# A change to a kernel

A Trainium2 kernel in Tile for eight cores. Each change is traced through the code before it is run; then its result is given, and at the end why.

## The inputs

From the reference program:

~~~python
kernel_name = 'mk_macaron_d1_jaxref_r4_acb5e0'
_drawn_inputs = setup_float32
def setup_float32(seed: int=0):
    np.random.seed(seed)
    _w = jnp.asarray
    def _L0_attn_setup():
        import jax, jax.numpy as jnp
        import numpy as np
        B, S, D, H = (2, 512, 256, 16)
        DK = D // H
        NEG = -65504.0
        key = jax.random.key(0)
        ks = jax.random.split(key, 5)
        scale = 1.0 / np.sqrt(D)
        return {'x': jax.random.normal(ks[0], (B, S, D), dtype=jnp.float32), 'W_q': jax.random.normal(ks[1], (D, D), dtype=jnp.float32) * scale, 'W_k': jax.random.normal(ks[2], (D, D), dtype=jnp.float32) * scale, 'W_v': jax.random.normal(ks[3], (D, D), dtype=jnp.float32) * scale, 'W_o': jax.random.normal(ks[4], (D, D), dtype=jnp.float32) * scale}
    _L0_attn_in = _L0_attn_setup()
    def _L0_ffn_setup():
        import jax, jax.numpy as jnp
        import numpy as np
        B, S, D = (4, 1024, 256)
        H = 1024
        RH = 256
        E = 16
        K = 2
        NS = 1
        def _swiglu(x, w1, w2, w3):
            return jax.nn.silu(x @ w1) * (x @ w2) @ w3
        key = jax.random.key(0)
        ks = jax.random.split(key, 9)
        s = 0.02
        return {'x': jax.random.normal(ks[0], (B, S, D), dtype=jnp.float32), 'router_w': jax.random.normal(ks[1], (D, E), dtype=jnp.float32) * s, 'expert_bias': jnp.zeros((E,), dtype=jnp.float32), 'shared_w1': jax.random.normal(ks[2], (NS, D, H), dtype=jnp.float32) * s, 'shared_w2': jax.random.normal(ks[3], (NS, D, H), dtype=jnp.float32) * s, 'shared_w3': jax.random.normal(ks[4], (NS, H, D), dtype=jnp.float32) * s, 'routed_w1': jax.random.normal(ks[5], (E, D, RH), dtype=jnp.float32) * s, 'routed_w2': jax.random.normal(ks[6], (E, D, RH), dtype=jnp.float32) * s, 'routed_w3': jax.random.normal(ks[7], (E, RH, D), dtype=jnp.float32) * s}
    _L0_ffn_in = _L0_ffn_setup()
    _d = {'L0_attn_x': _L0_attn_in['x'], 'L0_attn_W_q': _L0_attn_in['W_q'], 'L0_attn_W_k': _L0_attn_in['W_k'], 'L0_attn_W_v': _L0_attn_in['W_v'], 'L0_attn_W_o': _L0_attn_in['W_o'], 'L0_ffn_router_w': _L0_ffn_in['router_w'], 'L0_ffn_expert_bias': _L0_ffn_in['expert_bias'], 'L0_ffn_shared_w1': _L0_ffn_in['shared_w1'], 'L0_ffn_shared_w2': _L0_ffn_in['shared_w2'], 'L0_ffn_shared_w3': _L0_ffn_in['shared_w3'], 'L0_ffn_routed_w1': _L0_ffn_in['routed_w1'], 'L0_ffn_routed_w2': _L0_ffn_in['routed_w2'], 'L0_ffn_routed_w3': _L0_ffn_in['routed_w3']}
    _x0 = _d['L0_attn_x']
    _d['L0_attn_x'] = jax.random.normal(jax.random.fold_in(jax.random.key(0), 1), (8, 512, 256), dtype=_x0.dtype)
    del _x0
    return _d
def setup_float32(seed=0):
    import zlib
    import numpy as np
    out = dict(_drawn_inputs(seed))
    spreads = {'L0_ffn_expert_bias': (0.0, 0.54)}
    factors = {'L0_ffn_router_w': 5.86,
     'L0_ffn_routed_w1': 4.339,
     'L0_ffn_routed_w2': 4.295,
     'L0_ffn_routed_w3': 4.292}
    for name, (base, spread) in spreads.items():
        noise = np.random.default_rng([zlib.crc32(name.encode()), seed]).standard_normal(out[name].shape)
        drawn = base * np.exp(spread * noise) if base else spread * noise
        out[name] = jnp.asarray(drawn.astype(out[name].dtype))
    for name, factor in factors.items():
        out[name] = (out[name] * factor).astype(out[name].dtype)
    return out
def setup_inputs():
    return {k: jnp.asarray(v).astype(jnp.bfloat16) for k, v in setup_float32(0).items()}
~~~

## The kernel

This version passes the check below.

~~~python
import numpy as np
import concourse.bass as bass
import concourse.tile as tile
from concourse import mybir
F32 = mybir.dt.float32
BF = mybir.dt.bfloat16
FH = mybir.dt.float16
I32 = mybir.dt.int32
U32 = mybir.dt.uint32
ACT = mybir.ActivationFunctionType
ALU = mybir.AluOpType
AX = mybir.AxisListType
PSUM = bass.MemoryType.PSUM
def input_shard_spec():
    return {"L0_attn_x": (("core_a", "core_b", "hbm"), None, None)}
class K:
    pass
def layernorm(k, x):
    nc = k.nc
    st = k.small.tile([128, 4, 6], F32, name="bnst")
    mv = k.small.tile([128, 4, 2], F32, name="bnmv")
    for t in range(4):
        nc.vector.bn_stats(st[:, t], x[:, t])
        nc.vector.bn_aggr(mv[:, t], st[:, t])
    rstd = k.small.tile([128, 4], F32, name="rstd")
    nc.vector.tensor_scalar(rstd[:], mv[:, :, 1], 1e-5, None, op0=ALU.add)
    nc.gpsimd.tensor_tensor(rstd[:], rstd[:], k.mhalf[:, 0:4], op=ALU.pow)
    xn = k.work.tile([128, 4, 256], F32, name="xn")
    for t in range(4):
        nc.vector.tensor_scalar(xn[:, t], x[:, t], mv[:, t, 0:1], rstd[:, t : t + 1], op0=ALU.subtract, op1=ALU.mult)
    return xn, mv
def transpose_x(k, xn, low):
    nc = k.nc
    xT = k.work.tile([128, 2, 512], FH, name="xT")
    xL = k.work.tile([128, 2, 512], FH, name="xL") if low else None
    for d in range(2):
        ps = k.ps_m.tile([128, 512], F32, name="tp", tag="m")
        for t in range(4):
            nc.tensor.transpose(ps[:, t * 128 : (t + 1) * 128], xn[:, t, d * 128 : (d + 1) * 128], k.id32[:])
        nc.scalar.activation(xT[:, d], ps[:], ACT.Copy)
        if low:
            nc.vector.tensor_tensor(xL[:, d], ps[:], xT[:, d], op=ALU.subtract)
    return xT, xL
LIGHT = 64
NWIDE = 6
def ffn(k, x, ins, last=False, hook=None):
    nc, tc = k.nc, k.tc
    xn, mv = layernorm(k, x)
    warm = k.small.tile([1, 1], F32, name="warm")
    nc.scalar.activation(warm[:], mv[0:1, 0, 1:2], ACT.Silu)
    xT, xL = transpose_x(k, xn, True)
    xh = k.work.tile([128, 4, 256], FH, name="xh")
    nc.gpsimd.tensor_copy(xh[:], xn[:])
    y = k.ps_y.tile([128, 4, 256], F32, name="y")
    def up_half(w1, w2, g, pool=False, h=None):
        h1 = k.ps_h.tile([128, 512], F32, name="h1")
        h3 = k.ps_h.tile([128, 512], F32, name="h3")
        for d in range(2):
            nc.tensor.matmul(h1[:], w1(d), xT[:, d], start=(d == 0), stop=(d == 1))
        for d in range(2):
            nc.tensor.matmul(h3[:], w2(d), xT[:, d], start=(d == 0), stop=(d == 1))
        s = k.hs.tile([128, 512], FH, name="s")
        nc.scalar.activation(s[:], h1[:], ACT.Silu)
        if g is not None:
            s2 = k.hs.tile([128, 512], FH, name="s2")
            nc.vector.tensor_tensor(s2[:], s[:], g, op=ALU.mult)
            s = s2
        if h is None:
            h = k.hs.tile([128, 512], FH, name="h")
        if pool:
            u = k.hs.tile([128, 512], FH, name="u")
            nc.scalar.activation(u[:], h3[:], ACT.Copy)
            nc.gpsimd.tensor_tensor(h[:], u[:], s[:], op=ALU.mult)
        else:
            nc.vector.tensor_tensor(h[:], h3[:], s[:], op=ALU.mult)
        return h
    def down_half(h, w3, first=False, final=False):
        for t in range(4):
            nc.tensor.matmul(y[:, t], h[:, t * 128 : (t + 1) * 128], w3, start=(first and t % 2 == 0), stop=final,
                             skip_group_check=True)
    def shared_up(j, **kw):
        return up_half(lambda d: k.sw1[:, d, j * 128 : (j + 1) * 128], lambda d: k.sw2[:, d, j * 128 : (j + 1) * 128], None, **kw)
    def shared(j, first=False, pool=False):
        down_half(shared_up(j, pool=pool), k.sw3[:, j], first=first)
    lg = k.ps_m.tile([128, 4, 16], F32, name="lg", tag="m")
    for t in range(4):
        for i, (src, d) in enumerate(((xT, 0), (xT, 1), (xL, 0), (xL, 1))):
            nc.tensor.matmul(lg[:, t], src[:, d, t * 128 : (t + 1) * 128], k.rwb[:, d], start=(i == 0), stop=(i == 3))
    th = k.small.tile([128, 4, 16], F32, name="th")
    nc.scalar.activation(th[:], lg[:], ACT.Tanh, scale=0.5)
    sel = k.small.tile([128, 4, 16], F32, name="sel")
    nc.vector.scalar_tensor_tensor(sel[:], th[:], 0.5, k.bias[:], op0=ALU.mult, op1=ALU.add)
    m8 = k.small.tile([128, 4, 8], F32, name="m8")
    i8 = k.small.tile([128, 4, 8], U32, name="i8")
    for t in range(4):
        nc.vector.max_with_indices(m8[:, t], i8[:, t], sel[:, t])
    oh = k.small.tile([128, 2, 4, 16], FH, name="oh")
    nc.vector.tensor_tensor(oh[:], k.iota16[:].unsqueeze(1).unsqueeze(1).to_broadcast([128, 2, 4, 16]),
                            i8[:, :, 0:2].rearrange("p t c -> p c t").unsqueeze(3).to_broadcast([128, 2, 4, 16]), op=ALU.is_equal)
    ohs = k.small.tile([128, 4, 16], FH, name="ohs")
    nc.vector.tensor_tensor(ohs[:], oh[:, 0], oh[:, 1], op=ALU.add)
    cps = k.ps_m.tile([16, 32], F32, name="cps", tag="m")
    for t in range(4):
        nc.tensor.matmul(cps[:, 0:16], k.onesh[:, 0:16], ohs[:, t], start=(t == 0), stop=(t == 3))
    for t in range(4):
        nc.tensor.matmul(cps[:, 16:17], ohs[:, t], k.onesh[:, 0:1], start=(t == 0), stop=(t == 3))
    cnt = cps[:, 0:17]
    key = k.small.tile([16, 17], F32, name="key")
    nc.vector.tensor_scalar(key[:], cnt, LIGHT + 0.5, 64.0, op0=ALU.is_gt, op1=ALU.mult)
    nc.vector.scalar_tensor_tensor(key[:], key[:], -32.0, cnt, op0=ALU.add, op1=ALU.mult)
    nc.vector.tensor_tensor(key[:], key[:], k.iota17[:], op=ALU.subtract)
    gt = k.small.tile([16, 16], F32, name="gt")
    nc.vector.tensor_scalar(gt[:], key[:, 0:16], key[:, 16:17], None, op0=ALU.is_gt)
    slot = k.small.tile([16, 1], F32, name="slot")
    nc.vector.tensor_reduce(slot[:], gt[:], axis=AX.X, op=ALU.add)
    perm = k.small.tile([16, 16], FH, name="perm")
    nc.vector.tensor_scalar(perm[:], k.iota16[0:16, :], slot[:], None, op0=ALU.is_equal)
    ewl = k.small.tile([16, 3], FH, name="ewl")
    lt = k.small.tile([16, 1], F32, name="lt")
    nc.vector.tensor_scalar(lt[:], cnt[:, 16:17], LIGHT + 0.5, None, op0=ALU.is_lt)
    nc.vector.tensor_scalar(ewl[:, 0:1], cnt[:, 16:17], LIGHT + 0.5, None, op0=ALU.is_gt)
    nc.vector.scalar_tensor_tensor(ewl[:, 1:2], cnt[:, 16:17], 0.5, lt[:], op0=ALU.is_gt, op1=ALU.mult)
    eps_ = k.ps_m.tile([1, 32], F32, name="eps", tag="m")
    nc.tensor.matmul(eps_[:, 0:16], k.pidxh[0:16, :], perm[:], start=True, stop=True)
    nc.tensor.matmul(eps_[:, 16:18], k.onesh[0:16, 0:1], ewl[:, 0:2], start=True, stop=True)
    eid = k.small.tile([1, 32], I32, name="eid")
    nc.vector.tensor_copy(eid[:, 0:18], eps_[:, 0:18])
    rr = k.small.tile([1, 2], F32, name="rr")
    more = k.small.tile([1, 1], F32, name="more")
    nc.vector.tensor_scalar(more[:], eps_[:, 17:18], 8.5, None, op0=ALU.is_gt)
    nc.vector.tensor_scalar(rr[:, 0:1], eps_[:, 17:18], -1.0, 16.0, op0=ALU.mult, op1=ALU.add)
    nc.vector.tensor_scalar(rr[:, 0:1], rr[:, 0:1], 2.0, -float(NWIDE), op0=ALU.max, op1=ALU.add)
    nc.vector.tensor_scalar(rr[:, 1:2], eps_[:, 16:17], -1.0, 8.0, op0=ALU.mult, op1=ALU.add)
    nc.vector.tensor_scalar(rr[:], rr[:], more[:], None, op0=ALU.mult)
    nc.vector.tensor_scalar(eid[:, 18:19], rr[:, 0:1], float(NWIDE), None, op0=ALU.add)
    nc.vector.tensor_tensor(eid[:, 19:20], rr[:, 1:2], eps_[:, 16:17], op=ALU.add)
    nc.vector.tensor_tensor(eid[:, 20:21], eid[:, 18:19], eid[:, 19:20], op=ALU.is_lt)
    ew = {}
    for grp in ((12, 13, 14, 15), (0,), (8, 9, 10, 11), (1,), (2,), (3,), (4,), (5,)):
        rs = {}
        for names in (("routed_w1", "routed_w2"), ("routed_w3",)):
            for i in grp:
                if i not in rs:
                    rs[i] = nc.sync.value_load(eid[0:1, i : i + 1], min_val=0, max_val=15)
                for nm in names:
                    w = k.ew.tile([128, 2, 256], BF, name=f"e{nm}{i}")
                    nc.sync.dma_start(out=w[:], in_=ins["L0_ffn_" + nm][bass.ds(rs[i], 1)].rearrange("e (k p) h -> p (e k) h", p=128))
                    ew.setdefault(i, []).append(w)
    sg = k.small.tile([128, 4, 16], F32, name="sg")
    nc.gpsimd.tensor_scalar(sg[:], th[:], 0.5, 0.5, op0=ALU.mult, op1=ALU.add)
    gate = k.small.tile([128, 4, 16], FH, name="gate")
    nc.vector.tensor_tensor(gate[:], ohs[:], sg[:], op=ALU.mult)
    rk = k.ps_m.tile([128, 4, 16], F32, name="rk", tag="m")
    for t in range(4):
        for u in range(t):
            nc.tensor.matmul(rk[:, t], k.ones128[:], ohs[:, u], start=(u == 0), stop=False)
        nc.tensor.matmul(rk[:, t], k.tri[:], ohs[:, t], start=(t == 0), stop=True)
    rank = k.small.tile([128, 4, 16], FH, name="rank")
    nc.vector.tensor_tensor(rank[:], rk[:], ohs[:], op=ALU.mult)
    gT = k.work.tile([16, 512], FH, name="gT")
    rT = k.work.tile([16, 512], FH, name="rT")
    gps = k.ps_m.tile([16, 2, 512], FH, name="gps", tag="m")
    for c, src in enumerate((gate, rank)):
        for t in range(4):
            nc.tensor.transpose(gps[:, c, t * 128 : (t + 1) * 128], src[:, t], k.idh[:])
    nc.scalar.activation(gT[:], gps[:, 0], ACT.Copy)
    nc.vector.tensor_copy(rT[:], gps[:, 1])
    perml = k.small.tile([16, 16], FH, name="perml")
    nc.vector.tensor_scalar(perml[:], perm[:], lt[:], None, op0=ALU.mult)
    sps = k.ps_m.tile([128, 2, 4, 16], F32, name="sps", tag="m")
    for t in range(4):
        nc.tensor.matmul(sps[:, 0, t], rT[:, t * 128 : (t + 1) * 128], perm[:], start=True, stop=True)
        nc.tensor.matmul(sps[:, 1, t], gT[:, t * 128 : (t + 1) * 128], perml[:], start=True, stop=True)
    srt = k.small.tile([128, 2, 4, 16], FH, name="srt")
    nc.vector.tensor_copy(srt[:], sps[:])
    def expert(i):
        dense(ew[i], perm[:, i : i + 1])
    def dense(ws, pc):
        w1, w2, w3 = ws
        gp = k.ps_m.tile([128, 512], F32, name="gp", tag="m")
        nc.tensor.matmul(gp[:], pc.to_broadcast([16, 128]), gT[:], start=True, stop=True)
        g = k.hs.tile([128, 512], FH, name="g")
        nc.scalar.activation(g[:], gp[:], ACT.Copy)
        for j in range(2):
            h = up_half(lambda d: w1[:, d, j * 128 : (j + 1) * 128], lambda d: w2[:, d, j * 128 : (j + 1) * 128], g[:])
            down_half(h, w3[:, j])
    def lights(lo, n):
        st = {}
        L = LIGHT
        def pick():
            st["P"] = P = k.lt.tile([128, 4, 4, L], FH, name="P")
            st["G"] = G = k.lt.tile([128, 4, 4, L], FH, name="G")
            sh = [128, 4, n, L]
            nc.vector.tensor_tensor(P[:, :, 0:n], srt[:, 0, :, lo : lo + n].unsqueeze(3).to_broadcast(sh),
                                    k.iotaL[:].unsqueeze(1).unsqueeze(1).to_broadcast(sh), op=ALU.is_equal)
            nc.gpsimd.tensor_tensor(G[:, :, 0:n], P[:, :, 0:n], srt[:, 1, :, lo : lo + n].unsqueeze(3).to_broadcast(sh), op=ALU.mult)
        def gather():
            xg = k.ps_m.tile([128, 2, 4 * L], F32, name="xg", tag="m")
            for d in range(2):
                for t in range(4):
                    nc.tensor.matmul(xg[:, d, 0 : n * L], xh[:, t, d * 128 : (d + 1) * 128],
                                     st["P"][:, t, 0:n].rearrange("p e s -> p (e s)"), start=(t == 0), stop=(t == 3))
            st["xg"] = xs = k.lt.tile([128, 2, 4, L], FH, name="xs")
            nc.vector.tensor_copy(xs[:, :, 0:n].rearrange("p d e s -> p d (e s)"), xg[:, :, 0 : n * L])
        def flip():
            gt_ = k.ps_m.tile([128, 2, 512], FH, name="gt_", tag="m")
            for pr in range(n // 2):
                for t in range(4):
                    nc.tensor.transpose(gt_[:, pr, t * 128 : (t + 1) * 128],
                                        st["G"][:, t, pr * 2 : pr * 2 + 2].rearrange("p e s -> p (e s)"), k.idh[:])
            st["GT"] = GT = k.lt.tile([128, 2, 512], FH, name="GT")
            nc.scalar.activation(GT[:, 0 : n // 2], gt_[:, 0 : n // 2], ACT.Copy)
        def up():
            xs = st["xg"]
            h1 = k.ps_h.tile([128, 2, 4, L], F32, name="h1")
            h3 = k.ps_h.tile([128, 2, 4, L], F32, name="h3")
            for wi, h in ((0, h1), (1, h3)):
                for j in range(2):
                    for e in range(n):
                        for d in range(2):
                            nc.tensor.matmul(h[:, j, e], ew[lo + e][wi][:, d, j * 128 : (j + 1) * 128], xs[:, d, e],
                                             start=(d == 0), stop=(d == 1))
            s = k.hs.tile([128, 2, 4, L], FH, name="s")
            nc.scalar.activation(s[:, :, 0:n], h1[:, :, 0:n], ACT.Silu)
            st["h"] = h = k.hs.tile([128, 2, 4, L], FH, name="h")
            nc.vector.tensor_tensor(h[:, :, 0:n], h3[:, :, 0:n], s[:, :, 0:n], op=ALU.mult)
        def down():
            yy = k.ps_m.tile([128, 2, 256], F32, name="yy", tag="m")
            for pr in range(n // 2):
                for j in range(2):
                    for e in range(2):
                        nc.tensor.matmul(yy[e * L : (e + 1) * L, pr], st["h"][:, j, pr * 2 + e], ew[lo + pr * 2 + e][2][:, j],
                                         start=(j == 0), stop=(j == 1), skip_group_check=True)
            st["ys"] = ys = k.lt.tile([128, 2, 256], FH, name="ys")
            nc.vector.tensor_copy(ys[:, 0 : n // 2], yy[:, 0 : n // 2])
        def combine():
            for pr in range(n // 2):
                for t in range(4):
                    nc.tensor.matmul(y[:, t], st["GT"][:, pr, t * 128 : (t + 1) * 128], st["ys"][:, pr], start=False, stop=False,
                                     skip_group_check=True)
        return [pick, gather, flip, up, down, combine]
    for j in range(4):
        shared(j, first=(j == 0), pool=True)
    nwide = nc.values_load(eid[0:1, 16:17], min_val=0, max_val=16)
    rare = nc.values_load(eid[0:1, 20:21], min_val=0, max_val=1)
    la = lights(12, 4)
    lb = lights(8, 4)
    pick, gather, flip, up, down, combine = range(6)
    la[pick]()
    la[gather]()
    lb[pick]()
    lb[gather]()
    shared(4)
    la[flip]()
    lb[flip]()
    shared(5)
    la[up]()
    shared(6)
    la[down]()
    expert(0)
    la[combine]()
    lb[up]()
    if hook:
        hook()
    lb[down]()
    expert(1)
    lb[combine]()
    h7 = k.work.tile([128, 512], FH, name="h7")
    shared_up(7, h=h7)
    def wide(i):
        if i < NWIDE:
            with tc.If(nwide > i):
                expert(i)
                wide(i + 1)
    wide(2)
    with tc.If(rare > 0):
        lo = nc.values_load(eid[0:1, 18:19], min_val=2, max_val=15)
        hi = nc.values_load(eid[0:1, 19:20], min_val=0, max_val=15)
        with tc.For_i(lo, hi) as i:
            r = nc.sync.value_load(eid[0:1, bass.ds(i, 1)], min_val=0, max_val=15)
            ws = []
            for nm in ("routed_w1", "routed_w2", "routed_w3"):
                w = k.rare.tile([128, 2, 256], BF, name="r" + nm)
                nc.sync.dma_start(out=w[:], in_=ins["L0_ffn_" + nm][bass.ds(r, 1)].rearrange("e (k p) h -> p (e k) h", p=128))
                ws.append(w)
            pc = k.rare.tile([16, 1], FH, name="pc")
            nc.vector.tensor_copy(pc[:], perm[:, bass.ds(i, 1)])
            dense(ws, pc[:])
    down_half(h7, k.sw3[:, 7], final=True)
    if last:
        xo = k.work.tile([128, 4, 256], BF, name="xo")
    else:
        xo = k.res.tile([128, 4, 256], F32, name="xr")
    for t in range(4):
        nc.vector.scalar_tensor_tensor(xo[:, t], y[:, t], 0.5, x[:, t], op0=ALU.mult, op1=ALU.add)
    return xo
def attention(k, x):
    nc, tc = k.nc, k.tc
    xn, mv = layernorm(k, x)
    warm = k.small.tile([1, 1], F32, name="warm")
    nc.scalar.activation(warm[:], mv[0:1, 0, 0:1], ACT.Exp, scale=0.0)
    xT, _ = transpose_x(k, xn, False)
    qT = k.att.tile([128, 4, 512], FH, name="qT")
    kT = k.att.tile([128, 4, 512], FH, name="kT")
    qsq = k.att.tile([128, 4, 512], BF, name="qsq")
    ksq = k.att.tile([128, 4, 512], BF, name="ksq")
    def proj(g):
        for dst, w in ((qT, k.wq), (kT, k.wk)):
            ps = k.ps_m.tile([128, 512], F32, name="qk", tag="m")
            for d in range(2):
                nc.tensor.matmul(ps[:], w[:, d, g].rearrange("p j c -> p (j c)"), xT[:, d], start=(d == 0), stop=(d == 1))
            if dst is kT:
                nc.vector.tensor_scalar(dst[:, g], ps[:], k.c16[:], None, op0=ALU.add)
            elif g == 0:
                nc.scalar.activation(dst[:, g], ps[:], ACT.Copy)
            else:
                nc.vector.tensor_copy(dst[:, g], ps[:])
        nc.gpsimd.tensor_tensor(qsq[:, g], qT[:, g], qT[:, g], op=ALU.mult)
        nc.vector.tensor_tensor(ksq[:, g], kT[:, g], kT[:, g], op=ALU.mult)
    def units(b):
        u = []
        for gi in range(2):
            u.append([(jj, 0, gi, 0) for jj in range(2)])
            u.append([(jj, c0, gi, kt) for c0, kt in ((0, 1), (384, 3)) for jj in range(2)])
        u.append([(jj, gi * 256, gi, 2) for gi in range(2) for jj in range(2)])
        return u
    def diag(p, i):
        if i in (0, 2):
            return p[:, :, 0:128]
        if i in (1, 3):
            return p[:].rearrange("p j (s c) -> p j s c", s=4)[:, :, 0:4:3, :]
        return p[:].rearrange("p j (s c) -> p j s c", s=2)[:, :, :, 0:128]
    def scores(b, items, p):
        sp = k.ps_s.tile([128, 2, 512], F32, name="sp")
        for jj, c0, gi, kt in items:
            q0, g, j = kt * 128, b // 2 * 2 + gi, b % 2 * 2 + jj
            nc.tensor.matmul(sp[:, jj, c0 : c0 + 512 - q0], kT[32 * j : 32 * j + 32, g, q0 : q0 + 128],
                             qT[32 * j : 32 * j + 32, g, q0:], start=True, stop=True)
        nc.scalar.activation(p[:], sp[:], ACT.Exp, scale=0.25)
    v = k.v
    proj(0)
    first = [k.att.tile([128, 2, 512], BF, name=f"p{i}") for i in range(5)]
    for i, it in enumerate(units(0)):
        if i < 3:
            proj(i + 1)
        scores(0, it, first[i])
    nps = k.ps_m.tile([128, 2, 64], F32, name="nps", tag="m")
    for c, sq in enumerate((qsq, ksq)):
        for g in range(4):
            for t in range(4):
                i = g * 4 + t
                nc.tensor.matmul(nps[:, c, i * 4 : i * 4 + 4], sq[:, g, t * 128 : (t + 1) * 128], k.blk4[:], start=True, stop=True)
    nmx = k.small.tile([128, 2], F32, name="nmx")
    nc.vector.tensor_reduce(nmx[:], nps[:], axis=AX.X, op=ALU.max)
    nrow = k.ps_m.tile([1, 2, 128], F32, name="nrow", tag="m")
    for c in range(2):
        nc.tensor.matmul(nrow[:, c], nmx[:, c : c + 1], k.id32[:], start=True, stop=True)
    n2 = k.small.tile([1, 2], F32, name="n2")
    nc.vector.tensor_reduce(n2[:], nrow[:], axis=AX.X, op=ALU.max)
    nf = k.small.tile([1, 1], F32, name="nf")
    nc.vector.tensor_tensor(nf[:], n2[:, 0:1], n2[:, 1:2], op=ALU.mult)
    ni = k.small.tile([1, 1], I32, name="ni")
    nc.vector.tensor_scalar(ni[:], nf[:], 57600.0, None, op0=ALU.is_le)
    for t in range(4):
        ps = k.ps_m.tile([128, 256], F32, name="vp", tag="m")
        for d in range(2):
            nc.tensor.matmul(ps[:], xT[:, d, t * 128 : (t + 1) * 128], k.wv[:, d], start=(d == 0), stop=(d == 1))
        nc.vector.tensor_copy(v[:, t, :, 0:16], ps[:].rearrange("p (h c) -> p h c", h=16))
    safe = nc.values_load(ni[0:1, 0:1], min_val=0, max_val=1)
    with tc.If(safe == 0):
        mexp = k.att.tile([128, 4, 4, 4, 32], BF, name="mexp")
        nc.gpsimd.memset(mexp[:], 0.0)
        for t in range(4):
            n = (t + 1) * 128
            for g in range(4):
                for jp in range(2):
                    sp = k.ps_s.tile([128, 2, 512], F32, name="sp")
                    for jj in range(2):
                        nc.tensor.matmul(sp[:, jj, t * 128 : n], k.idb[:], k.cmask[:], start=True, stop=False)
                    for jj in range(2):
                        j = jp * 2 + jj
                        nc.tensor.matmul(sp[:, jj, t * 128 : n], qT[32 * j : 32 * j + 32, g, t * 128 : n],
                                         kT[32 * j : 32 * j + 32, g, t * 128 : n], start=False, stop=True)
                        if t:
                            nc.tensor.matmul(sp[:, jj, : t * 128], qT[32 * j : 32 * j + 32, g, t * 128 : n],
                                             kT[32 * j : 32 * j + 32, g, : t * 128], start=True, stop=True)
                    nc.vector.tensor_reduce(mexp[:, t, g, jp * 2 : jp * 2 + 2, 16], sp[:, :, :n], axis=AX.X, op=ALU.max, negate=True)
        for g in range(4):
            ps = k.ps_m.tile([128, 512], F32, name="mT", tag="m")
            for t in range(4):
                nc.tensor.matmul(ps[:, t * 128 : (t + 1) * 128], mexp[:, t, g].rearrange("p j c -> p (j c)"), k.idb[:], start=True, stop=True)
            nc.vector.tensor_tensor(qT[:, g], ps[:], qT[:, g], op=ALU.add)
        for i, it in enumerate(units(0)):
            scores(0, it, first[i])
    osb = k.att.tile([128, 4, 256], FH, name="osb")
    oT = k.att.tile([128, 2, 512], FH, name="oT")
    for b in range(4):
        o = k.ps_y.tile([128, 4, 2, 2, 17], F32, name="o")
        nc.tensor.matmul(o[:].rearrange("p t i j c -> p (t i j c)"), k.zero[:, 0:128], k.zero[:], start=True, stop=False, skip_group_check=True)
        for i, it in enumerate(units(b)):
            if b == 0:
                p = first[i]
            else:
                p = k.pp.tile([128, 2, 512], BF, name="p")
                scores(b, it, p)
            m = diag(p, i)
            sh = list(m.shape)
            tri = k.tri[:].unsqueeze(1)
            if len(sh) == 4:
                tri = tri.unsqueeze(1)
            nc.vector.tensor_tensor(m, m, tri.to_broadcast(sh), op=ALU.mult)
            for jj, c0, gi, kt in it:
                h = (b // 2 * 2 + gi) * 4 + b % 2 * 2 + jj
                for t in range(kt, 4):
                    c = c0 + (t - kt) * 128
                    nc.tensor.matmul(o[:, t, gi, jj], p[:, jj, c : c + 128], v[:, kt, h, 0:17], start=False, stop=(i == 4),
                                     skip_group_check=True)
        rl = k.small.tile([128, 4, 2, 2], F32, name="rl")
        nc.vector.reciprocal(rl[:], o[:, :, :, :, 16])
        for gi in range(2):
            h = (b // 2 * 2 + gi) * 4 + b % 2 * 2
            nc.vector.tensor_tensor(osb[:, :, h * 16 : h * 16 + 32].rearrange("p t (j c) -> p t j c", j=2), o[:, :, gi, :, 0:16],
                                    rl[:, :, gi].unsqueeze(3).to_broadcast([128, 4, 2, 16]), op=ALU.mult)
        if b % 2:
            d = b // 2
            ps = k.ps_m.tile([128, 512], FH, name="ot", tag="m")
            for t in range(4):
                nc.tensor.transpose(ps[:, t * 128 : (t + 1) * 128], osb[:, t, d * 128 : (d + 1) * 128], k.idh[:])
            nc.vector.tensor_copy(oT[:, d], ps[:])
    xo = k.res.tile([128, 4, 256], F32, name="xr")
    for t in range(4):
        ps = k.ps_m.tile([128, 256], F32, name="op", tag="m")
        for d in range(2):
            nc.tensor.matmul(ps[:], oT[:, d, t * 128 : (t + 1) * 128], k.wo[:, d], start=(d == 0), stop=(d == 1))
        nc.vector.tensor_tensor(xo[:, t], ps[:], x[:, t], op=ALU.add)
    return xo
def setup(k, ins):
    nc = k.nc
    c = k.const
    k.x0 = c.tile([128, 4, 256], BF, name="x0")
    for t in range(4):
        q = nc.sync if t < 2 else nc.scalar
        q.dma_start(out=k.x0[:, t], in_=ins["L0_attn_x"][0, t * 128 : (t + 1) * 128])
    k.rwb = rwb = c.tile([128, 2, 16], BF, name="rwb")
    nc.scalar.dma_start(out=rwb[:], in_=ins["L0_ffn_router_w"][:, :].rearrange("(k p) e -> p k e", p=128))
    bb = c.tile([128, 16], BF, name="bb")
    nc.scalar.dma_start(out=bb[:], in_=ins["L0_ffn_expert_bias"][:].unsqueeze(0).to_broadcast([128, 16]))
    k.sw1 = c.tile([128, 2, 1024], BF, name="sw1")
    nc.sync.dma_start(out=k.sw1[:], in_=ins["L0_ffn_shared_w1"][0].rearrange("(k p) h -> p k h", p=128))
    k.sw2 = c.tile([128, 2, 1024], BF, name="sw2")
    nc.sync.dma_start(out=k.sw2[:], in_=ins["L0_ffn_shared_w2"][0].rearrange("(k p) h -> p k h", p=128))
    k.sw3 = c.tile([128, 8, 256], BF, name="sw3")
    nc.sync.dma_start(out=k.sw3[:], in_=ins["L0_ffn_shared_w3"][0].rearrange("(j p) d -> p j d", p=128))
    k.wraw = c.tile([128, 4, 2, 256], BF, name="wraw")
    for i, nm in enumerate(("L0_attn_W_q", "L0_attn_W_k", "L0_attn_W_v", "L0_attn_W_o")):
        nc.scalar.dma_start(out=k.wraw[:, i], in_=ins[nm][:, :].rearrange("(k p) d -> p k d", p=128))
    idi = c.tile([128, 128], F32, name="idi")
    nc.vector.memset(idi[:], 1.0)
    k.id32 = c.tile([128, 128], F32, name="id32")
    nc.gpsimd.affine_select(k.id32[:], idi[:], pattern=[[1, 128]], compare_op=ALU.is_equal, fill=0.0, base=0, channel_multiplier=-1)
    k.mhalf = c.tile([128, 4], F32, name="mhalf")
    nc.vector.memset(k.mhalf[:], -0.5)
    k.idh = c.tile([128, 128], FH, name="idh")
    nc.vector.tensor_copy(k.idh[:], k.id32[:])
    k.iota17 = c.tile([16, 17], F32, name="iota17")
    k.iota16 = c.tile([128, 16], F32, name="iota16")
    nc.gpsimd.iota(k.iota16[:], pattern=[[1, 16]], base=0, channel_multiplier=0, allow_small_or_imprecise_dtypes=True)
    pi = c.tile([128, 1], I32, name="pi")
    nc.gpsimd.iota(pi[:], pattern=[[1, 1]], base=0, channel_multiplier=1)
    k.pidxh = c.tile([128, 1], FH, name="pidxh")
    nc.vector.tensor_copy(k.pidxh[:], pi[:])
    nc.vector.tensor_copy(k.iota17[:, 0:16], k.iota16[0:16, :])
    nc.vector.tensor_copy(k.iota17[:, 16:17], pi[0:16, :])
    k.onesh = c.tile([128, 32], FH, name="onesh")
    nc.vector.memset(k.onesh[:], 1.0)
    k.ones128 = c.tile([128, 128], FH, name="ones128")
    nc.vector.memset(k.ones128[:], 1.0)
    k.bias = c.tile([128, 4, 16], F32, name="bias")
    nc.vector.tensor_scalar(k.bias[:], bb[:].unsqueeze(1).to_broadcast([128, 4, 16]), 0.5, None, op0=ALU.add)
    k.tri = c.tile([128, 128], BF, name="tri")
    nc.gpsimd.affine_select(k.tri[:], idi[:], pattern=[[1, 128]], compare_op=ALU.is_ge, fill=0.0, base=0, channel_multiplier=-1)
    k.iotaL = c.tile([128, LIGHT], FH, name="iotaL")
    nc.gpsimd.iota(k.iotaL[:], pattern=[[1, LIGHT]], base=1, channel_multiplier=0, allow_small_or_imprecise_dtypes=True)
    k.pi = pi
def setup_attention(k):
    nc = k.nc
    c = k.const
    k.idb = c.tile([128, 128], BF, name="idb")
    nc.vector.tensor_copy(k.idb[:], k.id32[:])
    k.zero = c.tile([128, 272], FH, name="zero")
    nc.gpsimd.memset(k.zero[:], 0.0)
    k.cmask = c.tile([128, 128], BF, name="cmask")
    nc.gpsimd.affine_select(k.cmask[:], k.zero[:, 0:128], pattern=[[-1, 128]], compare_op=ALU.is_ge, fill=-1e30, base=0, channel_multiplier=1)
    k.c16 = c.tile([128, 1], F32, name="c16")
    pj = c.tile([128, 1], I32, name="pj")
    nc.vector.tensor_scalar(pj[:], k.pi[:], 31, None, op0=ALU.bitwise_and)
    nc.vector.tensor_scalar(k.c16[:], pj[:], 16.0, None, op0=ALU.is_equal)
    k.blk4 = c.tile([128, 4], BF, name="blk4")
    nc.vector.memset(k.blk4[:], 0.0)
    for j in range(4):
        nc.vector.memset(k.blk4[32 * j : 32 * j + 16, j : j + 1], 1.0)
    k.v = c.tile([128, 4, 16, 32], FH, name="v")
    nc.gpsimd.memset(k.v[:], 1.0)
    k.wq = c.tile([128, 2, 4, 4, 32], BF, name="wq")
    k.wk = c.tile([128, 2, 4, 4, 32], BF, name="wk")
    k.wv = c.tile([128, 2, 256], BF, name="wv")
    k.wo = c.tile([128, 2, 256], BF, name="wo")
    nc.gpsimd.memset(k.wq[:], 0.0)
    nc.gpsimd.memset(k.wk[:], 0.0)
    for i, dst in ((0, k.wq), (1, k.wk), (2, k.wv), (3, k.wo)):
        for d in range(2):
            ps = k.ps_m.tile([128, 256], BF, name="wt", tag="m")
            for kk in range(2):
                nc.tensor.transpose(ps[:, kk * 128 : (kk + 1) * 128], k.wraw[:, i, kk, d * 128 : (d + 1) * 128], k.idb[:])
            if i < 2:
                nc.vector.tensor_copy(dst[:, d, :, :, 0:16], ps[:].rearrange("p (g j c) -> p g j c", g=4, j=4))
            else:
                nc.vector.tensor_copy(dst[:, d], ps[:])
def kernel(tc, ins, outs):
    nc = tc.nc
    k = K()
    k.nc, k.tc = nc, tc
    with (
        tc.tile_pool(name="const", bufs=1) as k.const,
        tc.tile_pool(name="ew", bufs=1) as k.ew,
        tc.tile_pool(name="rare", bufs=1) as k.rare,
        tc.tile_pool(name="small", bufs=2) as k.small,
        tc.tile_pool(name="work", bufs=1) as k.work,
        tc.tile_pool(name="res", bufs=2) as k.res,
        tc.tile_pool(name="out", bufs=1) as outp,
    ):
        with (
            tc.tile_pool(name="hs", bufs=3) as k.hs,
            tc.tile_pool(name="lt", bufs=2) as k.lt,
            tc.tile_pool(name="ps_m", bufs=2, space=PSUM) as k.ps_m,
        ):
            setup(k, ins)
            x = k.x0
            with (
                tc.tile_pool(name="ps_h", bufs=2, space=PSUM) as k.ps_h,
                tc.tile_pool(name="ps_y", bufs=1, space=PSUM) as k.ps_y,
            ):
                x = ffn(k, x, ins, hook=lambda: setup_attention(k))
            with (
                tc.tile_pool(name="att", bufs=1) as k.att,
                tc.tile_pool(name="pp", bufs=3) as k.pp,
                tc.tile_pool(name="ps_s", bufs=2, space=PSUM) as k.ps_s,
                tc.tile_pool(name="ps_y2", bufs=2, space=PSUM) as k.ps_y,
            ):
                x = attention(k, x)
            with (
                tc.tile_pool(name="ps_h2", bufs=2, space=PSUM) as k.ps_h,
                tc.tile_pool(name="ps_y3", bufs=1, space=PSUM) as k.ps_y,
            ):
                xo = ffn(k, x, ins, last=True)
        every = outp.tile([128, 8, 1024], BF, name="every")
        with tc.collective(replica_groups=[list(range(8))], shared_outs=[every[:]], sems=1) as cc:
            (recv,) = cc.sems
            cc.remote_dma_broadcast_einops(every[:], xo[:].rearrange("p t d -> p (t d)"), remote_sem=recv, repeat="R p f -> S p R f")
            cc.wait_inc(recv, 16, acquire=[every[:]])
        nc.sync.dma_start(out=outs[0][:, :, :].rearrange("r (t p) d -> p r t d", p=128),
                          in_=every[:].rearrange("p r (t d) -> p r t d", t=4))
~~~

## The check

Each version is built for the chip and then run in the instruction-level simulator with its race detector on. The run must end, and the outputs must be finite and agree with the reference within bounds. A version can fail by a data race, a semaphore race, a deadlock, NaN or inf, wrong values, a read of memory that it has not written, or a refusal by the build. The simulator fills memory that was never written with NaN and refuses most reads of bytes that still belong to an earlier tile. Tile gives a tile its slot at its first write; tiles of one tag take their slots in the order in which the code first writes them, while other ready work may be reordered; a deadlock over slots is found when the kernel is built.

## Change 1, to the kernel above

~~~diff
--- before.py
+++ after.py
@@ -2,6 +2,7 @@
 import concourse.bass as bass
 import concourse.tile as tile
 from concourse import mybir
+from concourse.libnrt import PhysicalAddress, get_dma_mask_from_physical, logical_to_physical_core_id
 F32 = mybir.dt.float32
 BF = mybir.dt.bfloat16
 FH = mybir.dt.float16
@@ -125,15 +126,13 @@
     nc.tensor.matmul(eps_[:, 16:18], k.onesh[0:16, 0:1], ewl[:, 0:2], start=True, stop=True)
     eid = k.small.tile([1, 32], I32, name="eid")
     nc.vector.tensor_copy(eid[:, 0:18], eps_[:, 0:18])
-    rr = k.small.tile([1, 2], F32, name="rr")
-    more = k.small.tile([1, 1], F32, name="more")
-    nc.vector.tensor_scalar(more[:], eps_[:, 17:18], 8.5, None, op0=ALU.is_gt)
-    nc.vector.tensor_scalar(rr[:, 0:1], eps_[:, 17:18], -1.0, 16.0, op0=ALU.mult, op1=ALU.add)
-    nc.vector.tensor_scalar(rr[:, 0:1], rr[:, 0:1], 2.0, -float(NWIDE), op0=ALU.max, op1=ALU.add)
-    nc.vector.tensor_scalar(rr[:, 1:2], eps_[:, 16:17], -1.0, 8.0, op0=ALU.mult, op1=ALU.add)
-    nc.vector.tensor_scalar(rr[:], rr[:], more[:], None, op0=ALU.mult)
-    nc.vector.tensor_scalar(eid[:, 18:19], rr[:, 0:1], float(NWIDE), None, op0=ALU.add)
-    nc.vector.tensor_tensor(eid[:, 19:20], rr[:, 1:2], eps_[:, 16:17], op=ALU.add)
+    more = k.small.tile([1, 2], F32, name="more")
+    nc.vector.tensor_scalar(more[:, 0:1], eps_[:, 17:18], 8.5, None, op0=ALU.is_gt)
+    nc.vector.tensor_scalar(more[:, 1:2], eps_[:, 16:17], -1.0, 8.0, op0=ALU.mult, op1=ALU.add)
+    lo = k.small.tile([1, 1], F32, name="lo")
+    nc.vector.tensor_scalar(lo[:], eps_[:, 17:18], -1.0, 16.0, op0=ALU.mult, op1=ALU.add)
+    nc.vector.tensor_scalar(eid[:, 18:19], lo[:], float(NWIDE), 2.0, op0=ALU.min, op1=ALU.max)
+    nc.vector.scalar_tensor_tensor(eid[:, 19:20], more[:, 1:2], more[:, 0:1], eps_[:, 16:17], op0=ALU.mult, op1=ALU.add)
     nc.vector.tensor_tensor(eid[:, 20:21], eid[:, 18:19], eid[:, 19:20], op=ALU.is_lt)
     ew = {}
     for grp in ((12, 13, 14, 15), (0,), (8, 9, 10, 11), (1,), (2,), (3,), (4,), (5,)):
@@ -516,6 +515,27 @@
                 nc.vector.tensor_copy(dst[:, d, :, :, 0:16], ps[:].rearrange("p (g j c) -> p g j c", g=4, j=4))
             else:
                 nc.vector.tensor_copy(dst[:, d], ps[:])
+def gather_out(k, xo, every, out):
+    nc, tc = k.nc, k.tc
+    dst = out[:, :, :].rearrange("r (t p) d -> r p t d", p=128)
+    q = [nc.sync, nc.scalar]
+    ET = mybir.EngineType
+    with tc.collective(replica_groups=[list(range(8))], shared_outs=[every[:]], sems=7) as cc:
+        for arm in tc.SwitchCoreId([ET.Pool, ET.SP, ET.Activation]):
+            rank = arm.logical % 8
+            root = PhysicalAddress.from_phys(
+                logical_to_physical_core_id(arm.logical - rank, arm.node_id_4), node_id=arm.node_id_4)
+            if rank:
+                cc.remote_dma(every[:, rank - 1], xo[:].rearrange("p t d -> p (t d)"), remote_sem=cc.sems[rank - 1],
+                              pid=root.pnc, routing_id=root.rid,
+                              dma_engine_mask=get_dma_mask_from_physical(arm.pa.phys, root.phys))
+            else:
+                cc.wait_entry_barrier(synchronizes=[every[:]])
+                nc.sync.dma_start(out=dst[0], in_=xo[:])
+                for r in range(1, 8):
+                    src = logical_to_physical_core_id(arm.logical + r, arm.node_id_4)
+                    cc.wait_inc(cc.sems[r - 1], get_dma_mask_from_physical(src, root.phys).bit_count(), acquire=[every[:, r - 1]])
+                    q[r % 2].dma_start(out=dst[r], in_=every[:, r - 1].rearrange("p (t d) -> p t d", t=4))
 def kernel(tc, ins, outs):
     nc = tc.nc
     k = K()
@@ -529,6 +549,7 @@
         tc.tile_pool(name="res", bufs=2) as k.res,
         tc.tile_pool(name="out", bufs=1) as outp,
     ):
+        every = outp.tile([128, 7, 1024], BF, name="every")
         with (
             tc.tile_pool(name="hs", bufs=3) as k.hs,
             tc.tile_pool(name="lt", bufs=2) as k.lt,
@@ -553,10 +574,4 @@
                 tc.tile_pool(name="ps_y3", bufs=1, space=PSUM) as k.ps_y,
             ):
                 xo = ffn(k, x, ins, last=True)
-        every = outp.tile([128, 8, 1024], BF, name="every")
-        with tc.collective(replica_groups=[list(range(8))], shared_outs=[every[:]], sems=1) as cc:
-            (recv,) = cc.sems
-            cc.remote_dma_broadcast_einops(every[:], xo[:].rearrange("p t d -> p (t d)"), remote_sem=recv, repeat="R p f -> S p R f")
-            cc.wait_inc(recv, 16, acquire=[every[:]])
-        nc.sync.dma_start(out=outs[0][:, :, :].rearrange("r (t p) d -> p r t d", p=128),
-                          in_=every[:].rearrange("p r (t d) -> p r t d", t=4))
+        gather_out(k, xo, every, outs[0])
~~~

### Trace

1. Hunks in order.
 - Import: adds `PhysicalAddress`, `get_dma_mask_from_physical`, `logical_to_physical_core_id`.
 - Rare-loop bounds: drops tile `rr`, widens `more` to [1, 2], adds tile `lo` [1, 1], and rewrites `eid` columns 18 and 19. Column 20 keeps its line.
 - New `gather_out`: seven semaphores, per-core arms, `remote_dma` from seven cores to one, local stores on sync and scalar.
 - `every` becomes [128, 7, 1024] and is created before the inner pools.
 - The broadcast, its wait of 16 and the full store on each core go; a call to `gather_out` replaces them.

2. Rare bounds. Let n be `eps_[:, 17]` (nonempty light experts) and w be `eps_[:, 16]` (heavy ones), with w + n <= 16. The old code gave start (max(16-n, 2) - 6)*more + 6 and end (8-w)*more + w. The new start is `float(NWIDE), 2.0, op0=ALU.min, op1=ALU.max`, that is max(min(16-n, 6), 2). The new end is (8-w)*more + w, unchanged.
 - n = 5, w = 10: old start 6, new min(11, 6) = 6; end 10 in both.
 - n = 8, w = 8: start 6 and end 8 in both.
 - n = 12, w = 3: start 4 and end 8 in both.
 - n = 15, w = 1: start 2 and end 8 in both.
 - n = 9: old start 7, new start 6; end 8. This is the only differing value.

3. Does n = 9 count slot 6 twice? `wide` covers slots 2 to 5 and the light groups cover 8 to 15. With w = 7 slot 6 holds a heavy expert that no other call covers, so the new start includes it. With w < 7 slot 6 is an empty expert, since the sort key puts empty ones between heavy and light; its column of `gT` through `perm` is zero and `dense` adds zero. No double count exists. The new bound covers at least as much as the old one.

4. Could light slots be done twice by `wide`? `tc.If(nwide > i)` runs only for i < w, and w <= 16-n. A start below 6 equals 16-n or 2, so it is never below w except when the clamp to 2 applies, where w <= 1 for n = 15 and w <= 2 for n = 14. No overlap.

5. Operands. `scalar_tensor_tensor(eid[:, 19:20], more[:, 1:2], more[:, 0:1], eps_[:, 16:17], ...)` has one PSUM tensor, one SBUF tensor and one SBUF pointer scalar, all at partition 0. The Trainium skill's PSUM page allows VectorE one PSUM tensor input, and pointer scalars do not count. Both columns of `more` are written by earlier lines. `lo` is written before the min/max reads it. The integer values are small and exact in fp32. The ranges of `values_load`, 2..15 and 0..15, hold: end is at most 16 only if w = 16, and the passing limits are the same there.

6. The Python name `lo` is later rebound by `lo = nc.values_load(...)`. Does a closure see the tile instead of an index? `lights(lo, n)` has its own parameter, and `up_half`, `dense` and `wide` do not use it. The tile is not read after column 18 is written. Closed.

7. Lifetime of `every`. It needs 7*1024*2 = 14,336 bytes, below the earlier 16,384, in the outermost `out` pool. If the pool did not previously coexist with the inner tiles, the sum is roughly const 33 KiB, ew 42, rare 3, small 6, work 15, res 8, hs 15, lt 16, attention 34 plus 6, and every 14: about 192 KiB against about 208. There is room. No inner tile has `every`'s tag, and an early tile protects the destination from being memory that an earlier tile still uses.

8. Senders. For rank 1, `cc.remote_dma(every[:, 0], xo..., remote_sem=cc.sems[0], pid=root.pnc ...)`; for rank 4, slice 3 and semaphore 3; for rank 7, slice 6 and semaphore 6. Each slice is 1024 bf16, and `xo` viewed as `p (t d)` is 4*256 = 1024 bf16. Slices are disjoint and indices stay in 0..6. `root` comes from `arm.logical - rank`, which is 0 for cores 0 to 7.

9. Could a sender write before the root is ready? `shared_outs=[every[:]]` declares the destination, and the root arm, which sends nothing, calls `cc.wait_entry_barrier(synchronizes=[every[:]])`. The sender side relies on the collective's own entry handling in `remote_dma`, as the removed broadcast did; its interior lines are not printed. The root has no earlier local access to `every` that could conflict.

10. Receiver counts. For r = 1 the wait is on `cc.sems[0]`, for r = 4 on `sems[3]`, for r = 7 on `sems[6]`. The value is the bit count of `get_dma_mask_from_physical(src, root.phys)`; the sender passes the mask of `(arm.pa.phys, root.phys)`, with src the physical id of logical 0 + r, so the same pair. The Trainium skill's DMA page says each participating engine's last descriptor posts a +1 after its data; the mask's count matches one post per engine. The full count is awaited, so an intermediate value cannot pass.

11. Can another increment meet a wait? One semaphore has one sender, one transfer and one wait, so no other source's completion can fill the count, which is the sharing hazard that DMA page warns about. Closed by `cc.sems[rank - 1]` against `cc.sems[r - 1]`.

12. Stores on the root. `dst[0]` is [128, 4, 256], as is `xo`. For r = 1, 3, 5, 7 the queue is scalar, for r = 2, 4, 6 sync; each reads `every[:, r - 1]` after its acquire and writes a disjoint `dst[r]`. Completion order between queues does not matter. Engines Pool, SP and Activation in `SwitchCoreId` include those that issue here. The read of `xo` after VectorE's last writes is a tracked dependency.

13. Coverage of outputs. The old code stored all eight rows on every core; now only the core with rank 0 stores, and seven cores leave their `outs[0]` untouched. Is the output read from each core? `input_shard_spec` names only an input; how the output is assembled is not printed. If all copies were compared, unwritten bytes would appear as NaN. The printed lines show a complete output on rank 0 only, and nothing that reads the others.

14. Weighing. The bounds hunk agrees or covers more, the shapes match, and counts and semaphores pair one to one. The riskiest new access is the remote write into `every[:, rank - 1]` and its read by the stores, closed by the collective's own entry handling in `remote_dma` and the per-source `cc.wait_inc(... .bit_count(), acquire=...)`. The remaining doubt is the seven unwritten copies of the output. The forecast is a pass.

Verdict before the run: it passes the check (chance of passing: 70 in 100).

### Result

The version passed the check.

## Why change 1 passed

A near version read memory that it had not written, or went out of bounds:

~~~text
concourse.bass_interp.WorkerFailure: Worker process crashed during simulation: 3 (exit code 1)
Worker 3 raised RuntimeError: Attempt to read data for sbuf tensor every_115 (id: 6) accessed memory that's uninitialized
~~~

From that version to this one:

~~~diff
--- before.py
+++ after.py
@@ -520,7 +520,7 @@
     dst = out[:, :, :].rearrange("r (t p) d -> r p t d", p=128)
     q = [nc.sync, nc.scalar]
-    nc.sync.dma_start(out=dst[0], in_=xo[:])
+    ET = mybir.EngineType
     with tc.collective(replica_groups=[list(range(8))], shared_outs=[every[:]], sems=7) as cc:
-        for arm in tc.SwitchCoreId([mybir.EngineType.Pool]):
+        for arm in tc.SwitchCoreId([ET.Pool, ET.SP, ET.Activation]):
             rank = arm.logical % 8
             root = PhysicalAddress.from_phys(
@@ -532,9 +532,9 @@
             else:
                 cc.wait_entry_barrier(synchronizes=[every[:]])
+                nc.sync.dma_start(out=dst[0], in_=xo[:])
                 for r in range(1, 8):
                     src = logical_to_physical_core_id(arm.logical + r, arm.node_id_4)
                     cc.wait_inc(cc.sems[r - 1], get_dma_mask_from_physical(src, root.phys).bit_count(), acquire=[every[:, r - 1]])
-    for r in range(1, 8):
-        q[r % 2].dma_start(out=dst[r], in_=every[:, r - 1].rearrange("p (t d) -> p t d", t=4))
+                    q[r % 2].dma_start(out=dst[r], in_=every[:, r - 1].rearrange("p (t d) -> p t d", t=4))
 def kernel(tc, ins, outs):
     nc = tc.nc
~~~

The easiest place to break is who reads `every`. Each `cc.remote_dma(every[:, rank - 1], ...)` targets `pid=root.pnc`, so the seven slices land only in rank 0's SBUF; on ranks 1 to 7 no line writes `every`.

The near version ran `q[r % 2].dma_start(out=dst[r], in_=every[:, r - 1]...)` after the `SwitchCoreId` join, hence on every core. Worker 3, a sender, read its own never-written tile: "accessed memory that's uninitialized". This version indents that store into the `else` arm, and adds `ET.SP` and `ET.Activation`, whose queues issue it.

On the root, `cc.wait_inc` executes nothing itself; it holds back later accesses to the buffers it acquires. Slice `every[:, r - 1]` and semaphore `cc.sems[r - 1]` pair with the sender's `rank - 1`, and both sides take the mask of the same source and root, so each store waits for its own sender's full count. The Trainium skill's DMA page says each participating engine's increment lands after its data, so only the full count proves arrival.

The deciding rule comes from the message and the code: a core's `dma_start` may read only SBUF bytes written in its own copy. The check accepts the output from rank 0 alone. Nothing was run on a chip.

The trace in hindsight. Steps 8, 10 and 12 decided it, pairing slices, semaphores and stores inside the root arm; step 13 saw that only rank 0 stores.

Step 4 is false in "never below w except when the clamp to 2 applies": there is no exception, since at n = 15 the start is 2 and w <= 1. Steps 2 and 3 recount correctly; n = 9 is the only differing start.

Step 5's case w = 16 cannot occur: it needs 16 * 65 = 1040 selections of 512 * 2 = 1024.

Step 7's "an early tile protects the destination" is not supported: Tile gives a tile its slot at its first write, not at the `tile()` call, and `out` was already opened before the inner pools in the earlier version.

Step 9 rested on unprinted lines inside `remote_dma`, and step 13 left the seven unwritten outputs open. The result settles both for the check. The trace never asked whether a sender reads its own `every`.

To carry over. When an all-to-all broadcast becomes a gather to one core, check that every read of the receive tile sits in the arm of the core that receives, because on the senders the same tile name holds unwritten bytes.
